# A change to a kernel

A Trainium2 kernel in raw Bass. Each change is traced through the code before it is run; then its result is given, and at the end why.

## The inputs

From the reference program:

~~~python
kernel_name = 'mk_lm_tower_d1_tok_ids256_r4_4ba8a2'
~~~

The reference program's inputs, by name, type and shape:

~~~text
x: int32 [4, 512]
fside_BS_continuous_positions: float32 [4, 512]
L0_tok_emb: float32 [64, 64]
L0_tok_locality_shapes: float32 [64, 4]
L0_tok_w1: float32 [128, 64, 7]
L0_tok_b1: float32 [128]
L0_tok_w2: float32 [64, 128, 5]
L0_tok_b2: float32 [64]
L0_tok_w3: float32 [1, 64, 3]
L0_tok_b3: float32 [1]
L0_tok_multiscale_widths: float32 [4]
L0_tok_scale_weights: float32 [4]
L0_attn_f_in_proj_w: float32 [256, 64]
L0_attn_f_in_proj_b: float32 [256]
L0_attn_f_x_proj_w: float32 [384, 128]
L0_attn_f_x_proj_b: float32 [384]
L0_attn_f_dt_bias: float32 [128]
L0_attn_f_A_log: float32 [128, 16]
L0_attn_f_D_skip: float32 [128]
L0_attn_f_out_proj_w: float32 [64, 128]
L0_attn_f_out_proj_b: float32 [64]
L0_attn_b_in_proj_w: float32 [256, 64]
L0_attn_b_in_proj_b: float32 [256]
L0_attn_b_x_proj_w: float32 [384, 128]
L0_attn_b_x_proj_b: float32 [384]
L0_attn_b_dt_bias: float32 [128]
L0_attn_b_A_log: float32 [128, 16]
L0_attn_b_D_skip: float32 [128]
L0_attn_b_out_proj_w: float32 [64, 128]
L0_attn_b_out_proj_b: float32 [64]
L0_attn_norm_w: float32 [64]
L0_attn_norm_b: float32 [64]
L0_attn_conv_w: float32 [64, 1, 3]
L0_attn_conv_b: float32 [64]
L0_ffn_attention_mask: float32 [8, 1, 1, 1024]
L0_ffn_wr: float32 [64, 1]
L0_ffn_br: float32 [1]
L0_ffn_w1: float32 [64, 256]
L0_ffn_b1: float32 [256]
L0_ffn_w2: float32 [256, 64]
L0_ffn_b2: float32 [64]
~~~

## The kernel

This version passes the check below. Parts that the changes do not touch are left out, as marked.

~~~python
from contextlib import ExitStack
import numpy as np
import concourse.bass as bass
from concourse import mybir
ALU = mybir.AluOpType
ACT = mybir.ActivationFunctionType
F32 = mybir.dt.float32
BF16 = mybir.dt.bfloat16
I32 = mybir.dt.int32
BATCH, SEQ, D = 4, 512, 64
VOCAB = 64
HID = 128
K1, K2, K3 = 7, 5, 3
KD = 3
SCALES = 4
ST = SEQ // 128
TILES = BATCH * ST
DI, HEADS, P_DIM, N_DIM = 128, 8, 16, 16
G = 4
PL = P_DIM // G
FF = 256
CAP = SEQ // 2 - 1
UNITS = 2 * BATCH
LN_EPS = 1e-5
ROUND = 1.5 * 2.0 ** 23
TWO_PI = 6.283185
RE = 6
RT = 6
RX = 5
EARLY = 18
SPLITS = 3
PAIRS = (K1 + 1) // 2
RC = 6
RD = 8
RS = 8
RH = 8
LEAD_DT, LEAD_DECAY, LEAD_DX = 3, 2, 2
LAG = 5
def columns(parts):
    at, out = 0, {}
    for name, n in parts:
        out[name] = (at, at + n)
        at += n
    return out, at
W128, W128_N = columns(
    [("tok_w1", PAIRS * HID), ("embloc", D + 4), ("tok_w2", K2 * D), ("tok_b1", 1), ("b3", 1), ("widths", SCALES), ("sw", SCALES), ("br", 1),
     ("ffn_w2", 2 * D), ("ffn_b1", 2)]
    + [(f"{d}_{n}", k) for d in "fb" for n, k in
       (("xp_dt", DI), ("xp_B", DI), ("xp_C", DI), ("in_bx", 1), ("in_bz", 1), ("xp_bdt", 1), ("dt_bias", 1),
        ("xp_bB", 1), ("xp_bC", 1), ("D_skip", 1), ("A_log", P_DIM), ("out_w", D))])
W64, W64_N = columns(
    [("w3", K3), ("b2", 1), ("norm_w", 1), ("norm_b", 1),
     ("conv_w", KD), ("conv_b", 1), ("ffn_w1", FF), ("wr", 128), ("ffn_b2", 1)]
    + [(f"{d}_{n}", k) for d in "fb" for n, k in (("in_wx", DI), ("in_wz", DI), ("out_b", 1))])
FIRST = PAIRS * HID + D + 4
C128, C128_N = columns(
    [("sel", PL * 128), ("ssum", PL * 32), ("tri", 128), ("place", TILES), ("eps", 1), ("one", 1), ("mean", D), ("centering", D),
     ("eye", D), ("vocab", 1)])
CG = 6
POST = 5
def make_plan():
    plan = {}
    def steps(v, u, s, *which):
        for k, n in which:
            at = (u + (s + k) // P_DIM, (s + k) % P_DIM) if 0 <= u < UNITS else (u, s + k)
            plan.setdefault(at, []).append((n, v))
    ln1 = ((0, "ln1_center"), (1, "ln1_square"), (2, "ln1_var"), (3, "ln1_rstd"), (4, "ln1_out"))
    front_in = ((0, "in_proj_x"), (1, "in_proj_z"))
    front = ((0, "silu"), (1, "x_proj_dt"), (2, "x_proj_B"), (2, "softplus_arg"), (3, "softplus_log"), (3, "x_proj_C"),
             (4, "C_out"), (3, "dt_log1p"), (3, "dt_out"), (4, "dtx_out"), (4, "dt_parts"), (5, "dtx_parts"))
    post_f = ((0, "gate"), (3, "out_proj"), (4, "ln2_square"), (5, "ln2_var"), (6, "ln2_rstd"), (7, "ln2_scale"),
              (10, "ln2_out"))
    post_b = ((0, "gate"), (3, "out_proj"), (4, "h2"), (7, "ln3_center"), (8, "ln3_square"), (9, "ln3_var"),
              (10, "ln3_rstd"), (10, "ln3_out"), (11, "residual"))
    ffn = ((0, "ffn_route"), (1, "ffn_route_copy"), (2, "ffn_col"), (3, "ffn_col_copy"), (4, "ffn_rank0"),
           (5, "ffn_rank1"), (6, "ffn_rank2"), (7, "ffn_rank3"), (8, "ffn_up"), (9, "ffn_gelu"), (11, "ffn_rank_sum"),
           (12, "ffn_mask"), (12, "ffn_down"), (13, "ffn_out"))
    last_post = ((0, "gate"), (1, "out_proj"), (2, "h2"), (3, "ln3_center"), (4, "ln3_square"), (5, "ln3_var"),
                 (6, "ln3_rstd"), (7, "ln3_out"), (8, "residual"), (9, "ffn_route"), (10, "ffn_route_copy"),
                 (11, "ffn_col"), (12, "ffn_col_copy"), *((12, f"ffn_rank{t}") for t in range(ST)), (14, "ffn_up"), (14, "ffn_gelu"),
                 (16, "ffn_rank_sum"), (16, "ffn_mask"), (17, "ffn_down"), (18, "ffn_out"))
    ffn_before = ((0, "ffn_route"), (1, "ffn_route_copy"), (2, "ffn_col"), (3, "ffn_col_copy"), *((4, f"ffn_rank{t}") for t in range(ST)),
                  (4, "ffn_up"), (5, "ffn_gelu"), (6, "ffn_rank_sum"), (7, "ffn_mask"), (7, "ffn_down"), (8, "ffn_out"))
    steps(0, -1, 0, *ln1)
    steps(0, -1, 5, *front_in)
    steps(0, -1, 7, *front)
    steps(1, -1, 11, *ln1)
    steps(1, 0, 0, *front_in)
    for v in range(UNITS):
        if v + 1 < UNITS:
            steps(v + 1, v, 0 if v else 2, *front)
        if v >= 1:
            steps(v - 1, v, POST, *(post_f if v - 1 < BATCH else post_b))
        if v + 2 < BATCH:
            steps(v + 2, v, 6, *ln1)
        if v < BATCH:
            steps(v, v, 11, (0, "conv"), (1, "conv_out"))
        if v == BATCH:
            steps(v, v, CG, (0, "conv_gelu"))
            for b in range(BATCH):
                steps(b, v + b, (CG + 3, 12, 5, 5)[b], (0, "conv_add"))
        if v - 2 >= BATCH:
            steps(v - 2, v, 3, *ffn)
        if v + 2 < UNITS:
            steps(v + 2, v, 14, *front_in)
    steps(UNITS - 1, UNITS, 0, *last_post)
    steps(UNITS - 2, UNITS, 0, *ffn_before)
    slots = [(-1, s) for s in range(EARLY)] + [(u, s) for u in range(UNITS) for s in range(P_DIM)]
    slots += [(UNITS, s) for s in range(32)]
    return plan, slots
PLAN, SLOTS = make_plan()
CORE_SLOTS = [slot for slot in SLOTS if slot[0] >= 0]
def run(kind, *tiles):
    return [(kind, t) for t in tiles]
TOKEN_ORDER = (
    run("hidden1", 0, 1) + run("amp_exponent", 0) + run("envelope", 0, 1) + run("hidden1", 2, 3) + run("wave", 0, 1)
# ... lines 117 to 121 left out
    + run("envelope", 12, 13) + run("wave", 12, 13) + run("envelope", 14, 15) + run("field_out", 2) + run("wave", 14, 15)
    + run("slot", *range(5, EARLY)) + run("field_out", 3))
SLOTS_PE = {5: range(0, 1), 7: range(1, 3), 8: range(3, 7), 13: range(7, 10), 14: range(10, 13), 15: range(13, EARLY)}
SLOTS_POOL = {8: range(0, 5), 14: range(5, EARLY)}
SLOTS_DVE = {15: range(0, EARLY)}
AMPS_AT = 6
def early(slots):
    return [step for s in slots for step in PLAN.get((-1, s), [])]
SHARED_FILLS = {"ln1_center": ["m1"], "ln1_var": ["v1"], "in_proj_x": ["xi"], "in_proj_z": ["z"], "x_proj_dt": ["dt"],
# ... lines 131 to 134 left out
def number_fills():
    out, k = {}, 0
    for slot in SLOTS:
        for name, v in PLAN.get(slot, []):
            for product in SHARED_FILLS.get(name, []):
                out[product, v] = k
                k += 1
    return out
FILL = number_fills()
def build(nc, ids, w64, w128, pos, const, out):
    with ExitStack() as ctx:
        def sb(name, shape, dt=F32):
            return ctx.enter_context(nc.sbuf_tensor(name, shape, dt))
        def sem(name):
            return ctx.enter_context(nc.semaphore(name))
        bank = [ctx.enter_context(nc.psum_tensor(f"bank{i}", [128, 512], F32)) for i in range(8)]
# ... lines 151 to 157 left out
        def w64c(name, k=None):
            a, b = W64[name]
            return w64_sb[:, a:b] if k is None else w64_sb[:, a + k:a + k + 1]
        def w128c(name, k=None):
            a, b = W128[name]
            return w128_sb[:, a:b] if k is None else w128_sb[:, a + k:a + k + 1]
        def constc(name):
            a, b = C128[name]
            return const_sb[:, a:b]
        tok_w2 = w128c("tok_w2").rearrange("c (k o) -> c k o", k=K2)
        sel = constc("sel").rearrange("r (l n) -> r l n", l=PL)
        ssum = constc("ssum").rearrange("r (l n) -> r l n", l=PL)
        mean64 = constc("mean")[0:D, :]
        centering = constc("centering")[0:D, :]
        hot = sb("hot", [128, BATCH, SEQ + K1 - 1], BF16)
        first = w128_sb[:, 0:FIRST]
        first_rest = sb("first_rest", [128, 2, FIRST])
        first_split = sb("first_split", [128, SPLITS, FIRST], BF16)
        loc = sb("loc", [128, TILES, D + 4])
        center = sb("center", [128, TILES])
# ... lines 178 to 192 left out
        amps = sb("amps", [128, TILES, SCALES, D])
        hid1 = sb("hid1", [HID, BATCH, SEQ + K2 - 1])
        hid2 = amps[0:D, :, :, :].rearrange("p j s e -> p (j s e)")[:, 0:BATCH * (SEQ + K3 - 1)].rearrange(
            "p (b t) -> p b t", b=BATCH)
        xd = sb("xd", [128, RX, SEQ])
        nearest = sb("nearest", [128, SCALES, SEQ])
        turn = sb("turn", [128, RT, SCALES, SEQ])
        env = sb("env", [128, RE, SCALES, SEQ])
        h1 = sb("h1", [D, BATCH, SEQ])
        xn = sb("xn", [D, BATCH, SEQ + 2])
        y1n = ids_sb[0:D, :, :].bitcast(F32)
        s_load = [sem(f"s_load{i}") for i in range(6)]
        s_hot = sem("s_hot")
        s_first = sem("s_first")
        s_firsthi = sem("s_firsthi")
        s_pad = sem("s_pad")
        s_gather = sem("s_gather")
        s_ampexp = sem("s_ampexp")
        s_param = sem("s_param")
        s_wgt = sem("s_wgt")
        s_conv1 = sem("s_conv1")
        s_hid1 = sem("s_hid1")
        s_conv2 = sem("s_conv2")
        s_hid2 = sem("s_hid2")
        s_conv3 = sem("s_conv3")
        s_negb3 = sem("s_negb3")
        s_ctxexp = sem("s_ctxexp")
        s_amps = sem("s_amps")
        s_xd = sem("s_xd")
        s_square = sem("s_square")
        s_turned = sem("s_turned")
        s_turn = sem("s_turn")
        s_env = sem("s_env")
        s_sin = sem("s_sin")
        s_wave = sem("s_wave")
        s_last_wave = sem("s_last_wave")
        s_field = sem("s_field")
        s_fielddone = sem("s_fielddone")
        s_h1 = sem("s_h1")
        s_dve = sem("s_dve")
        s_act = sem("s_act")
        s_fill = [sem("s_fill0"), sem("s_fill1")]
        s_evac = [sem("s_evac0"), sem("s_evac1")]
        def filled(eng, product, v):
            eng.wait_ge(s_fill[FILL[product, v] % 2], FILL[product, v] // 2 + 1)
        def evacuated(eng, product, v):
            eng.wait_ge(s_evac[FILL[product, v] % 2], FILL[product, v] // 2 + 1)
        names = ("rstd1 xn sp_arg sp_abs sp_parts dt dtx rest rest2 gate rstd2 sc2 y1n cgelu h1c rstd3 xn3 hx "
                 "rankbits out bias A sel diag outbc outwc").split()
        S = {n: sem("s_" + n) for n in names}
        s_stack = [sem(f"s_stack{g}") for g in range(G)]
        s_outdma = [sem("s_outdma0"), sem("s_outdma1")]
        s_dtrep = sem("s_dtrep")
        s_dxrep = sem("s_dxrep")
        s_decay = sem("s_decay")
        s_drive = sem("s_drive")
        s_state = sem("s_state")
        s_hc = sem("s_hc")
        s_ysum = sem("s_ysum")
        arena = [turn[:, i, :, :].rearrange("p s t -> p (s t)") for i in range(RT)]
        arena += [env[:, i, :, :].rearrange("p s t -> p (s t)") for i in range(RE)]
        def cut(i, rows=128):
            return arena[i][0:rows, :].rearrange("p (a t) -> p a t", t=SEQ)
        xi, sp2 = cut(RT + RE - 2)[:, 0:3], cut(RT + RE - 2)[:, 3:4]
        zs, gated = cut(RT + RE - 1)[:, 0:3], cut(RT + RE - 1)[:, 3:4]
        dt, dtx, rest = (cut(RT - 2)[:, i:i + n] for i, n in ((0, 1), (1, 1), (2, 2)))
        sp = cut(RT - 1)[:, 0:3]
        hot_f = hot[:, :, :].rearrange("p b t -> p (b t)").bitcast(F32)
        ln1_x, ln1_sq, ln1_r = hot_f[0:D, 0:SEQ], hot_f[0:D, SEQ:2 * SEQ], first_split[0:D, :, :].rearrange("p i n -> p (i n)").bitcast(F32)[:, 0:SEQ]
        Bt, Ct = hid1[:, 0:2, 0:SEQ], hid1[:, 2:4, 0:SEQ]
        rest2 = first_rest[:, :, 0:SEQ]
        stack = amps[:, :, :, :].rearrange("p j s e -> p (j s e)").rearrange("p (q g t) -> p q g t", q=2, g=G)
        stack_hi = amps[:, :, :, :].rearrange("p j s e -> p (j s e)").bitcast(BF16).rearrange(
            "p (q g t w) -> p q g t w", q=2, g=G, w=2)[:, :, :, :, 1]
        pool_ = [cut(i)[:, k, :] for i in (*range(RT - 2), *range(RT, RT + RE - 2)) for k in range(4)]
        hacc = cut(RT + RE - 3, D)
        pool_ = pool_[:-4]
        ln_a, ln_b = (cut(RT + RE - 4, D)[:, 2 * i:2 * i + 2] for i in range(2))
        pool_ = pool_[:-4] + [nearest[:, i, :] for i in range(4)] + [xd[:, i, :] for i in range(RX)]
        decay, drive, state, hc = ([pool_.pop(0) for _ in range(n)] for n in (RD, RC, RS, RH))
        wrow = pos_sb[:, 0:1, :]
        bits = [hot[:, t, 0:SEQ] for t in range(ST)]
        tie = sb("tie", [128, ST, 128], BF16)
        ones_bf = sb("ones_bf", [128, D], BF16)
        wcol = sb("wcol", [128, ST])
        ffh = pos_sb[:, 1:3, :]
        ffin = hacc[:, 0:2, :]
        mask = hacc[:, 2, :]
        sel_bf = sb("sel_bf", [128, PL, 128], BF16)
        out_wc = sb("out_wc", [128, D])
        out_wsum = sb("out_wsum", [128, 1])
        out_bc = sb("out_bc", [D, 1])
        diag = sb("diag", [D, KD, D])
        neg_A = sb("neg_A", [128, 2, P_DIM])
        dt_b = sb("dt_b", [128, 2])
        block = ctx.enter_context(nc.Block())
        @block.sync
        def _(sp_):
            sp_.dma_start(first, w128[:, 0:FIRST]).then_inc(s_load[5], 16)
            sp_.dma_start(const_sb[:, :], const).then_inc(s_load[3], 16)
            sp_.dma_start(ids_sb[:, :, :], ids).then_inc(s_load[0], 16)
            sp_.dma_start(w128_sb[:, FIRST:], w128[:, FIRST:]).then_inc(s_load[2], 16)
            sp_.dma_start(w64_sb[:, :], w64).then_inc(s_load[1], 16)
            sp_.dma_start(pos_sb[:, :, :], pos).then_inc(s_load[4], 16)
            sources = (cut(RT - 2)[:, 0:2], cut(RT - 2)[:, 2:4], rest2)
            sp_.wait_ge(s_field, TILES)
            for v in range(UNITS):
                sp_.wait_ge(S["rest2"], 2 * v + 2)
                for g in range(G):
                    if v >= 1:
                        sp_.wait_ge(s_dtrep, P_DIM * (v - 1) + PL * (g + 1))
                        sp_.wait_ge(s_dxrep, P_DIM * (v - 1) + PL * (g + 1))
                    for j, source in enumerate(sources):
                        sp_.dma_start(stack[32 * j:32 * j + 32, :, g, :], source[32 * g:32 * g + 32, :, :])\
                           .then_inc(s_stack[g], 16)
            for b in range(BATCH):
                sp_.wait_ge(S["out"], b + 1)
                sp_.dma_start(out[:, b, :], ffin[:, b % 2, :]).then_inc(s_outdma[b % 2], 16)
            for i in range(2):
                sp_.wait_ge(s_outdma[i], 16 * BATCH // 2)
        @block.tensor
        def _(pe):
            mm = nc.tensor.matmul
            pe.wait_ge(s_first, 1)
            for j in range(TILES):
                b, t = divmod(j, ST)
                pe.wait_ge(s_hot, 2 * b + 2)
                for i in range(SPLITS):
                    last = mm(gathered[j // 6][:, (j % 6) * (D + 4):(j % 6 + 1) * (D + 4)],
                              hot[0:VOCAB, b, K1 // 2 + t * 128:K1 // 2 + (t + 1) * 128],
                              first_split[0:VOCAB, i, PAIRS * HID:], start=i == 0, stop=i == SPLITS - 1)
                last.then_inc(s_gather, 1)
            pe.wait_ge(s_pad, 1)
            def conv1(b):
                for k in range(PAIRS):
                    for i in range(SPLITS):
                        last = mm(conv_ps[b][:, :], first_split[:, i, k * HID:(k + 1) * HID], hot[:, b, 2 * k:2 * k + SEQ],
                                  start=k == 0 and i == 0, stop=k == PAIRS - 1 and i == SPLITS - 1)
                last.then_inc(s_conv1, 1)
            def conv2(b):
                pe.wait_ge(s_hid1, b + 1)
                for k in range(K2):
                    last = mm(conv_ps[b][0:D, :], tok_w2[:, k, :], hid1[:, b, k:k + SEQ], start=k == 0, stop=k == K2 - 1)
                last.then_inc(s_conv2, 1)
            def conv3(b):
                if b == 0:
                    pe.wait_ge(s_load[1], 16)
                    pe.wait_ge(s_load[3], 16)
                    mm(ctx_logit[0:D, TILES:TILES + 1], centering, w64c("f_out_b"), start=True, stop=True)
                pe.wait_ge(s_hid2, b + 1)
                for t in range(ST):
                    for k in range(K3):
                        last = mm(ctx_logit[:, b * ST + t:b * ST + t + 1],
                                  hid2[:, b, t * 128 + k:t * 128 + k + 128], w64c("w3", k),
                                  start=k == 0, stop=k == K3 - 1)
                last.then_inc(s_conv3, 1)
# ... lines 349 to 351 left out
            def fill(product, v, rows, pairs):
                k = FILL[product, v]
                if k >= 2:
                    pe.wait_ge(s_evac[k % 2], k // 2)
                for i, (lhsT, rhs) in enumerate(pairs):
                    last = mm(shared[k % 2][0:rows, 0:rhs.shape[-1]], lhsT, rhs, start=i == 0, stop=i == len(pairs) - 1)
                last.then_inc(s_fill[k % 2], 1)
            def small(name, v):
                d, b = divmod(v, BATCH)
                D_ = "fb"[d]
                if name == "ln1_center":
                    pe.wait_ge(s_h1, b + 1)
                    fill("m1", v, D, [(centering, h1[:, b, :])])
                elif name == "conv":
                    pe.wait_ge(S["diag"], 1)
                    fill("cv", v, D, [(diag[:, k, :], xn[:, b, k:k + SEQ]) for k in range(KD)])
                elif name == "ln1_var":
                    evacuated(pe, "m1", v)
                    fill("v1", v, D, [(mean64, ln1_sq)])
                elif name in ("in_proj_x", "in_proj_z"):
                    if d == 0:
                        pe.wait_ge(S["xn"], b + 1)
                        x = xn[:, b, 1:SEQ + 1]
                    else:
                        pe.wait_ge(S["y1n"], b + 1)
                        x = y1n[:, b, :]
                    if name == "in_proj_x":
                        fill("xi", v, 128, [(w64c(D_ + "_in_wx"), x)])
                    else:
                        fill("z", v, 128, [(w64c(D_ + "_in_wz"), x)])
                elif name == "x_proj_dt":
                    evacuated(pe, "xi", v)
                    fill("dt", v, 128, [(w128c(D_ + "_xp_dt"), xi[:, v % 3, :])])
                elif name == "x_proj_B":
# ... lines 386 to 410 left out
                elif name == "ffn_rank_sum":
                    pe.wait_ge(S["rankbits"], ST * (b + 1))
                    k = FILL["rank", v]
                    pe.wait_ge(s_evac[k % 2], k // 2)
# ... lines 415 to 427 left out
            def replicate(q, c):
                v, p = divmod(c, P_DIM)
                g, l = divmod(p, PL)
                rep, made, used = ((dt_rep, s_dtrep, s_decay), (dx_rep, s_dxrep, s_drive))[q]
                if l == 0:
                    pe.wait_ge(s_stack[g], 16 * SPLITS * (v + 1))
                    if v == 0:
                        pe.wait_ge(S["sel"], g + 2)
                if c >= 2:
                    pe.wait_ge(used, c - 1)
                mm(rep[c % 2][:, :], sel_bf[:, l, :], stack_hi[:, q, g, :], start=True, stop=True).then_inc(made, 1)
            def sum_n(c):
                v, p = divmod(c, P_DIM)
                g, l = divmod(p, PL)
                if p == 0 and v >= 2:
                    pe.wait_ge(S["gate"], v - 1)
                pe.wait_ge(s_hc, c + 1)
                mm(y_ps[v % 2][32 * g:32 * g + 32, :], ssum[:, l, :], hc[c % RH], start=l == 0, stop=l == PL - 1,
                   tile_position=(0, 32 * g)).then_inc(s_ysum, 1)
# ... lines 447 to 483 left out
        def _(ve):
            v_ = nc.vector
            chain = [0]
            def link(ins):
                chain[0] += 1
                ins.then_inc(s_dve, 1)
                ve.wait_ge(s_dve, chain[0])
# ... lines 491 to 519 left out
            def over_scales(a):
                return a.unsqueeze(2).to_broadcast([128, TILES, SCALES])
            def over_tiles(a):
                return a.unsqueeze(1).to_broadcast([128, TILES, SCALES])
# ... lines 524 to 531 left out
            def later_constants():
                v_.tensor_scalar(neg_b3[:, :], w128c("b3"), -1.0, None, ALU.mult).then_inc(s_negb3, 1)
                for d in range(2):
                    last = v_.tensor_tensor(dt_b[:, d:d + 1], w128c("fb"[d] + "_xp_bdt"), w128c("fb"[d] + "_dt_bias"), ALU.add)
                last.then_inc(S["bias"], 1)
                v_.memset(sel_bf[SPLITS * 32:128, :, :], 0.0)
                v_.tensor_copy(sel_bf[0:SPLITS * 32, :, :], sel[0:SPLITS * 32, :, :]).then_inc(S["sel"], 1)
                ve.wait_ge(s_load[1], 16)
                link(v_.tensor_reduce(out_wsum[:, :], w128c("f_out_w"), mybir.AxisListType.X, ALU.add))
                link(v_.tensor_scalar(out_wsum[:, :], out_wsum[:, :], -1.0 / D, None, ALU.mult))
                v_.tensor_scalar(out_wc[:, :], w128c("f_out_w"), out_wsum[:, :], None, ALU.add).then_inc(S["outwc"], 1)
                for k in range(KD):
                    last = v_.tensor_scalar(diag[:, k, :], constc("eye")[0:D, :], w64c("conv_w", k), None, ALU.mult)
                last.then_inc(S["diag"], 1)
            def amplitudes():
                link(v_.tensor_tensor(sw2[:, :], w128c("sw"), w128c("sw"), ALU.mult))
                ve.wait_ge(s_ampexp, 1)
                link(v_.tensor_scalar(amp_den[:, :], amp_exp[:, :], 1.0, None, ALU.add))
                link(v_.reciprocal(amp_scale[:, :], amp_den[:, :]))
                link(v_.tensor_tensor(scale_w[:, :, :], over_scales(amp_scale[:, :]), over_tiles(sw2[:, :]), ALU.mult))
                ve.wait_ge(s_ctxexp, 1)
                link(v_.tensor_scalar(ctx_den[:, :], ctx_exp[:, :], 1.0, None, ALU.add))
                link(v_.reciprocal(ctx_sig[:, :], ctx_den[:, :]))
                link(v_.tensor_tensor(ctx_w[:, :, :], over_scales(ctx_sig[:, :]), scale_w[:, :, :], ALU.mult))
# ... lines 556 to 559 left out
            def read(product, v):
                k = FILL[product, v]
                filled(ve, product, v)
                return shared[k % 2], s_evac[k % 2]
            def small(name, v):
                d, b = divmod(v, BATCH)
                D_ = "fb"[d]
                if name == "dt_log1p":
# ... lines 568 to 570 left out
                    ve.wait_ge(S["sp_abs"], v + 1)
                    link(v_.tensor_scalar(sp2[:, 0, :], sp[:, 0, :], 1.0, -1.0, ALU.add, ALU.add))
                    link(v_.tensor_tensor(sp2[:, 0, :], sp2[:, 0, :], sp[:, 0, :], ALU.subtract))
                elif name == "dt_out":
# ... lines 575 to 579 left out
                    link(v_.tensor_tensor(sp2[:, 0, :], sp[:, 2, :], sp2[:, 0, :], ALU.subtract))
                    v_.tensor_tensor(dt[:, 0, :], sp2[:, 0, :], sp[:, 1, :], ALU.add).then_inc(S["dt"], 1)
                elif name == "dtx_out":
                    ve.wait_ge(S["dt"], v + 1)
                    v_.tensor_tensor(dtx[:, 0, :], dt[:, 0, :], xi[:, v % 3, :], ALU.mult).then_inc(S["dtx"], 1)
                elif name == "gate":
# ... lines 586 to 588 left out
                    link(v_.scalar_tensor_tensor(gated[:, 0, :], xi[:, v % 3, :], w128c(D_ + "_D_skip"), y_ps[v % 2][:, :],
                                                 ALU.mult, ALU.add))
                    v_.tensor_tensor(gated[:, 0, :], gated[:, 0, :], zs[:, v % 3, :], ALU.mult).then_inc(S["gate"], 1)
                elif name == "ln2_scale":
# ... lines 593 to 595 left out
                elif name == "h2":
                    ps, ev = read("o", v)
                    ve.wait_ge(S["h1c"], b + 1)
                    v_.scalar_tensor_tensor(h1[:, b, :], ps[0:D, ::-1], w64c("b_out_b"), h1[:, b, :], ALU.add, ALU.add)\
                        .then_inc(ev, 1)
                elif name == "ln3_out":
# ... lines 602 to 610 left out
                elif name[:-1] == "ffn_rank":
                    t = int(name[-1])
                    if t == 0:
                        evacuated(ve, "w", v)
                        evacuated(ve, "wc", v)
                    here = slice(t * 128, (t + 1) * 128)
                    v_.tensor_scalar(bits[t][:, 0:(t + 1) * 128], wrow[:, 0, 0:(t + 1) * 128], wcol[:, t:t + 1], None, ALU.is_lt)
                    if t + 1 < ST:
                        v_.tensor_scalar(bits[t][:, (t + 1) * 128:], wrow[:, 0, (t + 1) * 128:], wcol[:, t:t + 1], None, ALU.is_le)
                    last = v_.scalar_tensor_tensor(tie[:, t, :], wrow[:, 0, here], wcol[:, t:t + 1], constc("tri"),
                                                   ALU.is_equal, ALU.mult)
                    last.then_inc(S["rankbits"], 1)
                elif name == "ffn_out":
                    ps, ev = read("y", v)
                    if b >= 2:
                        ve.wait_ge(s_outdma[b % 2], 16 * (b // 2))
                    evacuated(ve, "rank", v)
                    v_.scalar_tensor_tensor(ffin[:, b % 2, :], ps[0:D, :], w64c("ffn_b2"), mask[:, :], ALU.add, ALU.mult)\
                        .then_inc(ev, 1)
            def drive_step(c):
                v = c // P_DIM
                if c % P_DIM == 0:
                    evacuated(ve, "B", v)
                ve.wait_ge(s_dxrep, c + 1)
                v_.tensor_tensor(drive[c % RC], dx_rep[c % 2][:, :], Bt[:, v % 2, :], ALU.mult).then_inc(s_drive, 1)
            def scan_step(c):
                ve.wait_ge(s_decay, c + 1)
                ve.wait_ge(s_drive, c + 1)
                if c >= RS:
                    ve.wait_ge(s_hc, c - RS + 1)
                v_.tensor_tensor_scan(state[c % RS], decay[c % RD], drive[c % RC], 0.0,
                                      ALU.mult, ALU.add).then_inc(s_state, 1)
            ve.wait_ge(s_load[4], 16)
            def distance(j):
                if j >= RX:
                    ve.wait_ge(s_env, j - RX + 1)
                v_.tensor_scalar(xd[:, j % RX, :], pos_sb[:, j // ST, :], center[:, j:j + 1], None, ALU.subtract).then_inc(s_xd, 1)
            for j in range(TILES):
                if j == 0:
                    distance(0)
                if j >= 1:
                    ve.wait_ge(s_turn, j)
                if j >= RT:
                    ve.wait_ge(s_wave, j - RT + 1)
                ve.wait_ge(s_xd, j + 1)
                for s in range(SCALES):
                    last = v_.tensor_scalar(turn[:, j % RT, s, :], xd[:, j % RX, :], inv_w[:, j, s:s + 1], phase[:, j:j + 1],
                                            ALU.mult, ALU.add)
                last.then_inc(s_turned, 1)
                if j + 1 < TILES:
                    distance(j + 1)
                ve.wait_ge(s_turned, j + 1)
                v_.tensor_tensor(xd[:, j % RX, :], xd[:, j % RX, :], xd[:, j % RX, :], ALU.mult).then_inc(s_square, 1)
                link(v_.tensor_scalar(nearest[:, :, :], turn[:, j % RT, :, :], ROUND, -ROUND, ALU.add, ALU.add))
                v_.tensor_tensor(turn[:, j % RT, :, :], turn[:, j % RT, :, :], nearest[:, :, :], ALU.subtract).then_inc(s_turn, 1)
                if j == 2:
                    later_constants()
                if j == AMPS_AT:
                    amplitudes()
                if j == TILES - 1:
                    ve.wait_ge(s_env, TILES)
                    ve.wait_ge(s_sin, TILES)
                    v_.tensor_tensor(env[:, j % RE, :, :], env[:, j % RE, :, :], turn[:, j % RT, :, :], ALU.mult)\
                        .then_inc(s_last_wave, 1)
                for name, v in early(SLOTS_DVE.get(j, ())):
                    small(name, v)
            ve.wait_ge(s_field, TILES)
            for tile in decay:
                last = v_.memset(tile[:, 0:1], 0.0)
            last.then_inc(S["A"], 1)
            for g in range(G):
                v_.memset(stack[SPLITS * 32:128, :, g, :], 0.0).then_inc(S["sel"], 1)
            for u, s in CORE_SLOTS:
                for name, v in PLAN.get((u, s), []):
                    small(name, v)
                if 0 <= u < UNITS:
                    c = u * P_DIM + s
                    if c == 0:
                        for k in range(LEAD_DX):
                            drive_step(k)
                    if c + LEAD_DX < UNITS * P_DIM:
                        drive_step(c + LEAD_DX)
                    scan_step(c)
        @block.scalar
        def _(ac):
            act = nc.scalar.activation
            chain = [0]
            def link(ins):
                chain[0] += 1
                ins.then_inc(s_act, 1)
                ac.wait_ge(s_act, chain[0])
# ... lines 702 to 704 left out
            def hidden1(b):
                ac.wait_ge(s_conv1, b + 1)
                act(hid1[:, b, 2:2 + SEQ], conv_ps[b][:, :], ACT.Gelu, bias=w128c("tok_b1")).then_inc(s_hid1, 1)
            def hidden2(b):
                ac.wait_ge(s_conv2, b + 1)
                act(hid2[:, b, 1:1 + SEQ], conv_ps[b][0:D, :], ACT.Gelu, bias=w64c("b2")).then_inc(s_hid2, 1)
            def envelope(j):
                ac.wait_ge(s_square, j + 1)
                if j >= RE:
                    ac.wait_ge(s_field, j - RE + 1)
                for s in range(SCALES):
                    last = act(env[:, j % RE, s, :], xd[:, j % RX, :], ACT.Exp, scale=neg_half[:, j, s:s + 1])
                last.then_inc(s_env, 1)
            def wave(j):
                ac.wait_ge(s_turn, j + 1)
                act(turn[:, j % RT, :, :], turn[:, j % RT, :, :], ACT.Sin, scale=TWO_PI).then_inc(s_sin, 1)
            def field_out(b):
                ac.wait_ge(s_field, ST * (b + 1))
                act(h1[:, b, :], field_ps[b % 2][0:D, :], ACT.Copy).then_inc(s_h1, 1)
            def read(product, v):
                k = FILL[product, v]
                filled(ac, product, v)
                return shared[k % 2], s_evac[k % 2]
            def rstd(product, v, out_):
                ps, ev = read(product, v)
                act(out_, ps[0:D, :], ACT.Ln, bias=constc("eps")[0:D, :]).then_inc(ev, 1)
                evacuated(ac, product, v)
            def small(name, v):
                d, b = divmod(v, BATCH)
                D_ = "fb"[d]
# ... lines 735 to 743 left out
                elif name == "silu":
                    if v == 0:
                        ac.wait_ge(s_field, ST * (BATCH - 1))
                    if v >= 3:
                        ac.wait_ge(S["gate"], v - 2)
                    for product, bias, to in (("xi", "_in_bx", xi), ("z", "_in_bz", zs)):
                        ps, ev = read(product, v)
                        act(to[:, v % 3, :], ps[:, :], ACT.Silu, bias=w128c(D_ + bias)).then_inc(ev, 1)
                    nc.scalar.preload_act_table_set("natural_log_exp_and_others")
                elif name == "softplus_arg":
# ... lines 754 to 756 left out
                    if v:
                        ac.wait_ge(S["dt"], v)
                    act(sp[:, 0, :], ps[:, :], ACT.Abs, bias=dt_b[:, d:d + 1]).then_inc(S["sp_arg"], 1)
                    act(sp[:, 1, :], ps[:, :], ACT.Relu, bias=dt_b[:, d:d + 1]).then_inc(ev, 1)
                elif name == "softplus_log":
                    ac.wait_ge(S["sp_arg"], v + 1)
                    act(sp[:, 0, :], sp[:, 0, :], ACT.Exp, scale=-1.0).then_inc(S["sp_abs"], 1)
                    ac.wait_ge(S["sp_abs"], v + 1)
                    act(sp[:, 2, :], sp[:, 0, :], ACT.Ln, bias=constc("one")).then_inc(S["sp_parts"], 1)
                    ps, ev = read("B", v)
                    if v >= 2:
                        ac.wait_ge(s_drive, P_DIM * (v - 1))
                    act(Bt[:, v % 2, :], ps[:, :], ACT.Identity, bias=w128c(D_ + "_xp_bB")).then_inc(ev, 1)
                elif name == "C_out":
                    ps, ev = read("C", v)
                    if v >= 2:
                        ac.wait_ge(s_hc, P_DIM * (v - 1))
                    act(Ct[:, v % 2, :], ps[:, :], ACT.Identity, bias=w128c(D_ + "_xp_bC")).then_inc(ev, 1)
                elif name == "conv_out":
                    ps, ev = read("cv", v)
                    act(hacc[:, b, :], ps[0:D, :], ACT.Copy).then_inc(ev, 1)
                elif name == "ln2_square":
                    ps, ev = read("o", v)
                    if b:
                        ac.wait_ge(S["sc2"], b)
                    act(ln_a[:, 0, :], ps[0:D, :], ACT.Identity, bias=out_bc[:, :])
                    act(ln_b[:, 0, :], ps[0:D, :], ACT.Square, bias=out_bc[:, :]).then_inc(ev, 1)
                elif name == "ln2_rstd":
                    rstd("v2", v, ln_b[:, 1, :])
                    act(ln_b[:, 1, :], ln_b[:, 1, :], ACT.Exp, scale=-0.5).then_inc(S["rstd2"], 1)
                elif name == "ln2_out":
                    ac.wait_ge(S["sc2"], b + 1)
                    act(y1n[:, b, ::-1], ln_b[:, 0, :], ACT.Identity, bias=w64c("norm_b")).then_inc(S["y1n"], 1)
                elif name == "ln3_square":
                    ps, ev = read("m3", v)
# ... lines 792 to 800 left out
                elif name == "ffn_route_copy":
                    ps, ev = read("w", v)
                    if b:
                        evacuated(ac, "rank", v - 1)
                    act(wrow[:, 0, :], ps[:, :], ACT.Identity, bias=w128c("br")).then_inc(ev, 1)
                elif name == "conv_gelu":
                    evacuated(ac, "cv", BATCH - 1)
                    act(hacc[:, :, :], hacc[:, :, :], ACT.Gelu, bias=w64c("conv_b")).then_inc(S["cgelu"], 1)
                    nc.scalar.preload_act_table_set("natural_log_exp_and_others")
                elif name == "ffn_gelu":
                    if b:
                        filled(ac, "y", v - 1)
                    for i in range(2):
                        ps, ev = read(f"up{i}", v)
                        act(ffh[:, i, :], ps[:, :], ACT.Gelu_apprx_tanh, bias=w128c("ffn_b1", i)).then_inc(ev, 1)
                    nc.scalar.preload_act_table_set("natural_log_exp_and_others")
            def decay_step(c):
                d, p = c // P_DIM // BATCH, c % P_DIM
                ac.wait_ge(s_dtrep, c + 1)
                if c >= RD:
                    ac.wait_ge(s_state, c - RD + 1)
                act(decay[c % RD][:, 1:], dt_rep[c % 2][:, 1:], ACT.Exp, scale=neg_A[:, d, p:p + 1]).then_inc(s_decay, 1)
            def context(_):
                ac.wait_ge(s_conv3, BATCH)
                ac.wait_ge(s_negb3, 1)
                act(ctx_exp[:, :], ctx_logit[:, 0:TILES], ACT.Exp, bias=neg_b3[:, :], scale=-1.0).then_inc(s_ctxexp, 1)
                act(out_bc[:, :], ctx_logit[0:D, TILES:TILES + 1], ACT.Copy).then_inc(S["outbc"], 1)
                for d in range(2):
                    last = act(neg_A[:, d, :], w128c("fb"[d] + "_A_log"), ACT.Exp)
                link(last)
                link(act(neg_A[:, :, :], neg_A[:, :, :], ACT.Copy, scale=-1.0))
            def amp_exponent(_):
                ac.wait_ge(s_param, 1)
                act(amp_exp[:, :], loc[:, :, D + 2], ACT.Exp, scale=-1.0).then_inc(s_ampexp, 1)
            def slot(s):
                for name, v in early([s]):
                    small(name, v)
            ac.wait_ge(s_load[1], 16)
            jobs = {"hidden1": hidden1, "hidden2": hidden2, "envelope": envelope, "wave": wave, "context": context, "amp_exponent": amp_exponent,
                    "field_out": field_out, "slot": slot}
            for kind, t in TOKEN_ORDER:
                jobs[kind](t)
            ac.wait_ge(S["A"], 1)
            ac.wait_ge(S["bias"], 1)
            for u, s in CORE_SLOTS:
                for name, v in PLAN.get((u, s), []):
                    small(name, v)
                if 0 <= u < UNITS:
                    c = u * P_DIM + s
                    if c == 0:
                        for k in range(LEAD_DECAY):
                            decay_step(k)
                    if c + LEAD_DECAY < UNITS * P_DIM:
                        decay_step(c + LEAD_DECAY)
        @block.gpsimd
        def _(po):
            tt = nc.gpsimd.tensor_tensor
            def small(name, v):
# ... lines 859 to 861 left out
                    tt(xn[:, b, 1:SEQ + 1], ln1_x, ln1_r, ALU.mult).then_inc(S["xn"], 1)
                elif name in ("dt_parts", "dtx_parts"):
                    q = int(name == "dtx_parts")
                    po.wait_ge(S["dtx" if q else "dt"], v + 1)
                    upper = cut(RT - 2)[:, q, :].bitcast(BF16).rearrange("p (t w) -> p t w", w=2)[:, :, 1]
                    tt(rest[:, q, :], cut(RT - 2)[:, q, :], upper, ALU.subtract).then_inc(S["rest"], 1)
                    po.wait_ge(S["rest"], 2 * v + q + 1)
                    upper = rest[:, q, :].bitcast(BF16).rearrange("p (t w) -> p t w", w=2)[:, :, 1]
                    tt(rest2[:, q, :], rest[:, q, :], upper, ALU.subtract).then_inc(S["rest2"], 1)
                elif name == "conv_add":
                    po.wait_ge(S["cgelu"], 1)
                    tt(h1[:, v, :], h1[:, v, :], hacc[:, v, :], ALU.add).then_inc(S["h1c"], 1)
                elif name == "residual":
                    po.wait_ge(S["xn3"], b + 1)
                    tt(h1[:, b, :], h1[:, b, :], xn[:, b, 1:SEQ + 1], ALU.add).then_inc(S["hx"], 1)
                elif name == "ffn_out":
                    evacuated(po, "y", v)
                    po.wait_ge(S["hx"], b + 1)
                    tt(ffin[:, b % 2, :], ffin[:, b % 2, :], h1[:, b, :], ALU.add).then_inc(S["out"], 1)
            def read_out(c):
                v = c // P_DIM
                if c % P_DIM == 0:
                    evacuated(po, "C", v)
                po.wait_ge(s_state, c + 1)
                if c >= RH:
                    po.wait_ge(s_ysum, c - RH + 1)
                tt(hc[c % RH], state[c % RS], Ct[:, v % 2, :], ALU.mult).then_inc(s_hc, 1)
            for j in range(TILES - 1):
                po.wait_ge(s_env, j + 1)
                po.wait_ge(s_sin, j + 1)
                tt(env[:, j % RE, :, :], env[:, j % RE, :, :], turn[:, j % RT, :, :], ALU.mult).then_inc(s_wave, 1)
                for name, v in early(SLOTS_POOL.get(j, ())):
                    small(name, v)
            for u, s in CORE_SLOTS:
                for name, v in PLAN.get((u, s), []):
                    small(name, v)
                if 0 <= u < UNITS:
                    read_out(u * P_DIM + s)
def constants():
    c = {}
    r = np.arange(128)
    h_r, l_r = r % 32 // PL, r % PL
    c["sel"] = ((l_r[:, None, None] == np.arange(PL)[None, :, None])
                & (h_r[:, None, None] == (r // N_DIM)[None, None, :])).reshape(128, -1)
    q = np.arange(32)
# ... lines 907 to 910 left out
    c["place"] = np.tile(line.reshape(ST, 128).T, (1, BATCH))
# ... lines 912 to 921 left out
def kernel(**inputs):
# ... lines 923 to 926 left out
    def row(a, p=128):
        return np.broadcast_to(a.reshape(1, -1), (p, a.size))
    w1 = np.zeros((2, VOCAB, PAIRS, HID), np.float32)
    for k in range(K1):
        w1[k % 2, :, k // 2, :] = x["L0_tok_w1"][:, :, k].T
    embloc = np.zeros((128, D + 4), np.float32)
    embloc[:VOCAB] = np.concatenate([x["L0_tok_emb"], x["L0_tok_locality_shapes"]], 1)
    p128 = {
        "tok_w1": w1.reshape(128, -1), "embloc": embloc,
        "tok_w2": x["L0_tok_w2"].transpose(1, 2, 0).reshape(HID, -1), "tok_b1": x["L0_tok_b1"][:, None],
        "b3": row(x["L0_tok_b3"]), "widths": row(x["L0_tok_multiscale_widths"]), "sw": row(x["L0_tok_scale_weights"]),
        "br": row(x["L0_ffn_br"]),
# ... lines 939 to 960 left out
    def side_by_side(parts, places):
        return np.ascontiguousarray(np.concatenate([parts[n] for n in places], 1))
# ... lines 963 to 969 left out
    args = [nc.dram_tensor(n, a.shape, mybir.dt.from_np(a.dtype), kind="ExternalInput").ap() for n, a in arrays.items()]
    out = nc.dram_tensor("out", (D, BATCH, SEQ), F32, kind="ExternalOutput").ap()
# ... lines 972 to 975 left out
~~~

## The check

Each version is built for the chip and then run in the instruction-level simulator with its race detector on. The run must end, and the outputs must be finite and agree with the reference within bounds. A version can fail by a data race, a semaphore race, a deadlock, NaN or inf, wrong values, a read of memory that it has not written, or a refusal by the build. The simulator fills memory that was never written with NaN and refuses most reads of bytes that still belong to an earlier tile.

## Change 1, to the kernel above

~~~diff
--- before.py
+++ after.py
@@ -27,7 +27,7 @@
 RE = 6
 RT = 6
 RX = 5
-EARLY = 18
+EARLY = 16
 SPLITS = 3
 PAIRS = (K1 + 1) // 2
 RC = 6
@@ -56,8 +56,6 @@
 C128, C128_N = columns(
     [("sel", PL * 128), ("ssum", PL * 32), ("tri", 128), ("place", TILES), ("eps", 1), ("one", 1), ("mean", D), ("centering", D),
      ("eye", D), ("vocab", 1)])
-CG = 6
-POST = 5
 def make_plan():
     plan = {}
     def steps(v, u, s, *which):
@@ -90,15 +88,15 @@
         if v + 1 < UNITS:
             steps(v + 1, v, 0 if v else 2, *front)
         if v >= 1:
-            steps(v - 1, v, POST, *(post_f if v - 1 < BATCH else post_b))
+            steps(v - 1, v, LAG, *(post_f if v - 1 < BATCH else post_b))
         if v + 2 < BATCH:
             steps(v + 2, v, 6, *ln1)
         if v < BATCH:
             steps(v, v, 11, (0, "conv"), (1, "conv_out"))
         if v == BATCH:
-            steps(v, v, CG, (0, "conv_gelu"))
+            steps(v, v, 6, (0, "conv_gelu"))
             for b in range(BATCH):
-                steps(b, v + b, (CG + 3, 12, 5, 5)[b], (0, "conv_add"))
+                steps(b, v + b, (9, 12, 5, 5)[b], (0, "conv_add"))
         if v - 2 >= BATCH:
             steps(v - 2, v, 3, *ffn)
         if v + 2 < UNITS:
@@ -627,6 +625,10 @@
                     evacuated(ve, "rank", v)
                     v_.scalar_tensor_tensor(ffin[:, b % 2, :], ps[0:D, :], w64c("ffn_b2"), mask[:, :], ALU.add, ALU.mult)\
                         .then_inc(ev, 1)
+                    if v == UNITS - 1:
+                        evacuated(ve, "y", v)
+                        ve.wait_ge(S["hx"], b + 1)
+                        v_.tensor_tensor(ffin[:, b % 2, :], ffin[:, b % 2, :], h1[:, b, :], ALU.add).then_inc(S["out"], 1)
             def drive_step(c):
                 v = c // P_DIM
                 if c % P_DIM == 0:
@@ -874,7 +876,7 @@
                 elif name == "residual":
                     po.wait_ge(S["xn3"], b + 1)
                     tt(h1[:, b, :], h1[:, b, :], xn[:, b, 1:SEQ + 1], ALU.add).then_inc(S["hx"], 1)
-                elif name == "ffn_out":
+                elif name == "ffn_out" and v < UNITS - 1:
                     evacuated(po, "y", v)
                     po.wait_ge(S["hx"], b + 1)
                     tt(ffin[:, b % 2, :], ffin[:, b % 2, :], h1[:, b, :], ALU.add).then_inc(S["out"], 1)
~~~

### Trace

1. The diff, hunk by hunk.
 - `EARLY = 18` becomes 16. It touches `SLOTS`, the last ranges of `SLOTS_PE`, `SLOTS_POOL` and `SLOTS_DVE`, the `slot` run of `TOKEN_ORDER`, and through `SLOTS` the `FILL` numbering.
 - `CG = 6` and `POST = 5` are removed.
 - In `make_plan`, `POST` becomes `LAG`, `CG` becomes 6 and `CG + 3` becomes 9.
 - DVE `ffn_out`: for `v == UNITS - 1` two waits and a `tensor_tensor` add of `h1` into `ffin` are added, incrementing `S["out"]`.
 - Pool `ffn_out`: now only for `v < UNITS - 1`, so its two waits, its add and its increment of `S["out"]` disappear for v = 7.

2. Does a smaller `EARLY` drop any planned step? With u = -1, `steps` uses `(u, s + k)`. The ln1 of v = 0 occupies slots 0 to 4, `front_in` 5 and 6, `front` 7 to 12 (its largest k is 5), and the ln1 of v = 1 occupies 11 to 15. The largest slot is 15, and `range(16)` includes it. PE takes 13 to 15 at key 15, Pool 5 to 15 at key 14, DVE 0 to 15 at key 15, and the scalar engine 5 to 15. Slots 16 and 17 held nothing, so `number_fills` gives the same k to every product.

3. Do the renamed constants alter the plan? `LAG = 5` is printed near the top and equals the old `POST`. The conv values 6 and (9, 12, 5, 5) equal the old ones. Every key of `PLAN` and the append order at each key are unchanged. No printed line still uses either removed name.

4. Operands of the added DVE add: `ffin` is `hacc[:, 0:2, :]` and `h1` is `[D, BATCH, SEQ]`, both fp32 in SBUF on partitions 0 to 63. Output and inputs are `[64, 512]`. Both inputs start in quadrant 0. The instruction is legal, and its bytes have writers: `ffin[:, 1, :]` from the preceding DVE instruction, `h1[:, 3, :]` from the Pool residual.

5. Same-engine read after write on `ffin[:, 1, :]`. The Trainium skill's Vector page states that the DRAIN does not make a same-engine read-after-write safe without a semaphore. The preceding instruction does `.then_inc(ev, 1)`, where `ev` is the parity semaphore of `y`, and `evacuated(ve, "y", v)` waits for exactly `FILL["y", 7] // 2 + 1` on it. Fill k + 2 of one parity cannot start before evacuation k, so that count needs this evacuation. The read is covered.

6. `h1[:, 3, :]` and the old output in `ffin[:, 1, :]`. The residual of v = 7 increments `S["hx"]` as the fourth such increment, and DVE waits for `b + 1 = 4`. For the buffer, `ve.wait_ge(s_outdma[1], 16 * (3 // 2))` waits for 16, the complete DMA of b = 1. That in turn follows `S["out"] >= 2`. Both data dependencies of the new add are closed.

7. `S["out"]` now has two incrementing engines: Pool for v = 4, 5, 6 and DVE for v = 7. SP waits `b + 1` before each output DMA:
 - b = 0 waits for 1, b = 1 for 2, b = 2 for 3, b = 3 for 4.
 - The intended third increment is Pool's for v = 6, whose data is `ffin[:, 0, :]`.
 
 The question is whether anything places Pool's v = 6 increment before DVE's v = 7 increment.

8. Candidate one: `S["hx"] >= 4`. The plan puts residual of v = 7 at (8, 8) through `last_post`, and `ffn_out` of v = 6 also at (8, 8) through `ffn_before`. `steps(UNITS - 1, UNITS, 0, *last_post)` runs first, so the list at that key holds `("residual", 7)` ahead of `("ffn_out", 6)`. Pool issues the residual, increments `hx` to 4, and only afterwards waits on `evacuated(po, "y", 6)` and does its add for v = 6. The `hx` wait therefore orders only something earlier than the v = 6 add.

9. Candidate two: `s_outdma[1] >= 16`. It comes from the DMA of b = 1, which needs `S["out"] >= 2`. This puts Pool's v = 4 and v = 5 increments before DVE's, but not v = 6. The b = 2 DMA signals `s_outdma[0]`, which DVE does not wait for here.

10. Candidate three: DVE's own program order and the fill chain. DVE does its v = 6 `ffn_out` at (8, 8) and v = 7 at (8, 18). Pool's v = 6 add depends on the first, but nothing returns from that add to DVE. The shared-bank chain is evacuated by ACT and DVE only; Pool cannot access PSUM. After (8, 8) Pool has no more steps, since `ffn_out` of v = 7 was its last. Part of the `small` bodies is left out, and no printed line waits on `S["out"]` except SP's.

11. The consequence by values. After v = 4 and 5, `S["out"]` is 2. If DVE's v = 7 increment lands while Pool's v = 6 add is unfinished, the semaphore becomes 3, SP passes its b = 2 wait, and the DMA reads `ffin[:, 0, :]` while Pool may be writing it. In the usual timing Pool finishes around slot 8 and DVE reaches slot 18 much later, so the value would probably be right. Still, the wait for 3 can be met by either increment. Formerly all four came from Pool's one queue in order.

12. Other places, briefly. The middle trips v = 4 and v = 5 keep the Pool path, with the same counts. The final wait for 4 counts three Pool increments plus one DVE increment, so the total is correct and no hang follows. `ffin[:, 1, :]` of v = 5 was written by Pool before its DMA, which step 6 orders ahead of the new write.

13. Weighing. The constants are neutral, and the new add's operands are protected. The remaining fault is the third increment of `S["out"]`: Pool's for v = 6 and DVE's for v = 7 are unordered while SP waits for 3. That is structural on every schedule and concerns the semaphore itself; the possible early DMA read is its consequence. The forecast is a semaphore race reported on `S["out"]`, with the unordered DMA read as the second possibility.

Verdict before the run: it fails with a semaphore race (chance of passing: 9 in 100).

### Result

The version failed with a semaphore race.

~~~text
SemaphoreRace: DVE (I-3030) increments semaphore 158:s_out from 3 to 4 and is not ordered after SP (I-224)'s wait for it >= 3, which can be met by Pool (I-4402) (incremented it to 3) and also by this update: on hardware the wait may pass after either.
~~~

## Trying a fix

Step 7 found this fault, and steps 8 to 10 ruled out any ordering. The message's I-4402 is Pool's add for v = 6, I-3030 DVE's add for v = 7, and I-224 SP's wait for 3. DVE must count Pool's third `S["out"]` increment before its own.

~~~diff
--- before.py
+++ after.py
@@ -629,4 +629,5 @@
                         evacuated(ve, "y", v)
                         ve.wait_ge(S["hx"], b + 1)
+                        ve.wait_ge(S["out"], b)
                         v_.tensor_tensor(ffin[:, b % 2, :], ffin[:, b % 2, :], h1[:, b, :], ALU.add).then_inc(S["out"], 1)
             def drive_step(c):
~~~

For v = 7, b is 3, so DVE waits for the three Pool increments before adding the fourth. Its increment then follows every increment that SP's waits for 1, 2 and 3 count. Pool's v = 6 add needs only the DVE evacuation at (8, 8) and an earlier residual, so no cycle arises. The total stays 4. A second race hidden by the first remains possible but looks unlikely, since the data waits already cover both operands. Chance of passing: 93 in 100.

The patched version passed the check.

The run confirms that the check passes with DVE's last increment held behind Pool's third; the patched version was not run on a chip. The patch cures the fault but gives up overlap: DVE's v = 7 add cannot start before Pool's v = 6 add ends. Waiting for `s_outdma[0]` at 32 would order more. "needs only" in the forecast is false: Pool's queue first holds the v = 7 residual, which waits for `S["xn3"]` at 4. The line that increments `S["xn3"]` is left out, so that no cycle arises rests on the patched run, which ended.

## Why change 1 failed

The message and the patched run fit this rule: an increment that could meet a wait races with it when it is ordered neither after the wait nor after the increments that the wait counted. Formerly all four increments came from Pool in sequence, so each count named one add.

A chip could be harmed: the Trainium skill's architecture page says engines run in parallel and synchronise only through semaphores. With Pool late, SP may send `ffin[:, 0, :]` without its `h1` term (not run).

The trace in hindsight. The forecast was right. Step 7 decided it by listing which engine makes each increment of `S["out"]` and asking what orders v = 6 before v = 7; steps 8 to 10 hold. Step 10 admits that some `small` bodies are left out; the message confirms that DVE's increment is not ordered after SP's wait for 3. "In the usual timing Pool finishes around slot 8" in step 11 is a guess about speed, though the run did see Pool reach 3 first. The second possibility, an early DMA read of `ffin[:, 0, :]`, was not reported; the patched version closes it because `S["out"]` at 3 again requires Pool's add for v = 6.

To carry over. When a change moves one increment of a counting semaphore to another engine, check for each wait below the final count that every increment which it does not count, moved or not, is ordered after that wait or after the increments that it counts; waits that protect the moved instruction's data need not give that order.
